# Warm-up matmuls at the head of the tensor engine's stream, with the constant tile that feeds them written first on GpSimd

A Trainium2 kernel in raw Bass, reviewed for correctness before it was run.

## The reference

~~~python
import numpy as np
import jax
import jax.numpy as jnp
def _softmax(x, axis=-1):
    return jax.nn.softmax(x, axis=axis)
def _gelu(x):
    return jax.nn.gelu(x, approximate=True)
def _silu(x):
    return jax.nn.silu(x)
def _sigmoid(x):
    return jax.nn.sigmoid(x)
def _layernorm(x, axis=-1, eps=1e-05):
    m = jnp.mean(x, axis=axis, keepdims=True)
    v = jnp.var(x, axis=axis, keepdims=True)
    return (x - m) / jnp.sqrt(v + eps)
def _scatter_add(tgt, idx, src, axis=0):
    return tgt.at[idx].add(src)
def _segment_sum(src, seg, n):
    return jax.ops.segment_sum(src, seg, n)
kernel_name = 'mk_adj_resnorm_d2_adj_r2_625ab3'
def setup_inputs(seed: int=0):
    np.random.seed(seed)
    _w = jnp.asarray
    def _rec_inputs():
        import jax
        import jax.numpy as jnp
        _gk = jax.random.key(seed)
        x = 7.22e-05 + 1 * jax.random.normal(jax.random.fold_in(_gk, 1), (8, 1024, 256), jnp.float32)
        _a = jax.random.bernoulli(jax.random.fold_in(_gk, 2), 0.015625, (8, 1024, 1024))
        _a = jnp.logical_or(_a, jnp.swapaxes(_a, -1, -2))
        _a = jnp.logical_or(_a, jnp.eye(1024, dtype=bool))
        _af = _a.astype(jnp.float32)
        _af = _af * jax.random.uniform(jax.random.fold_in(_gk, 3), (8, 1024, 1024), jnp.float32, 0.05, 1)
        adj = _af
        return (x, adj)
    x, adj = _rec_inputs()
    def _L0_gnn_setup():
        import jax, jax.numpy as jnp
        import numpy as np
        EPS_LN = 1e-05
        def hypergraph_conv(x, adj, W, b):
            N, C, _ = adj.shape
            H = (adj != 0).astype(x.dtype)
            w = adj.reshape(N, -1)[:, :C]
            xw = jnp.einsum('ncd,hd->nch', x, W)
            Dn = jnp.einsum('nce,ne->nc', H, w)
            Dn = jnp.where(Dn > 0, 1.0 / Dn, 0.0)
            Be = H.sum(axis=1)
            Be = jnp.where(Be > 0, 1.0 / Be, 0.0)
            m = Be[:, :, None] * jnp.einsum('nce,nch->neh', H, xw)
            out = Dn[:, :, None] * jnp.einsum('nce,neh->nch', H, m)
            return out + b
        def layer_norm(x, g, b):
            mu = jnp.mean(x, axis=-1, keepdims=True)
            var = jnp.var(x, axis=-1, keepdims=True)
            return (x - mu) * jax.lax.rsqrt(var + EPS_LN) * g + b
        key = jax.random.key(seed)
        ks = jax.random.split(key, 4)
        N, C, Din, Dh, Dout = (16, 512, 256, 512, 256)
        x = jax.random.normal(ks[0], (N, C, Din), dtype=jnp.float32)
        adj = jax.random.uniform(ks[1], (N, C, C), dtype=jnp.float32, minval=0.1, maxval=1.0)
        W1 = jax.random.normal(ks[2], (Dh, Din), dtype=jnp.float32) * (1.0 / np.sqrt(Din))
        b1 = jnp.zeros((Dh,), dtype=jnp.float32)
        gamma = jnp.ones((Dh,), dtype=jnp.float32)
        beta = jnp.zeros((Dh,), dtype=jnp.float32)
        W2 = jax.random.normal(ks[3], (Dout, Dh), dtype=jnp.float32) * (1.0 / np.sqrt(Dh))
        b2 = jnp.zeros((Dout,), dtype=jnp.float32)
        return {'x': x, 'adj': adj, 'W1': W1, 'b1': b1, 'gamma': gamma, 'beta': beta, 'W2': W2, 'b2': b2}
    _L0_gnn_all = _L0_gnn_setup()
    _L0_gnn_in = {k: v for k, v in _L0_gnn_all.items() if k in ('W1', 'b1', 'gamma', 'beta', 'W2', 'b2')}
    del _L0_gnn_all
    def _L1_gnn_setup():
        import jax, jax.numpy as jnp
        import numpy as np
        EPS = 1e-06
        key = jax.random.key(seed)
        k1, k2, k3 = jax.random.split(key, 3)
        B, N, F, O = (8, 2048, 256, 256)
        x = jax.random.normal(k1, (B, N, F), dtype=jnp.float32)
        adj = jax.random.uniform(k2, (B, N, N), dtype=jnp.float32)
        W = jax.random.normal(k3, (O, 2 * F), dtype=jnp.float32) * (1.0 / np.sqrt(2 * F))
        return {'x': x, 'adj': adj, 'W': W}
    _L1_gnn_all = _L1_gnn_setup()
    _L1_gnn_in = {k: v for k, v in _L1_gnn_all.items() if k in ('W',)}
    del _L1_gnn_all
    return {'x': x, 'adj': adj, 'L0_gnn_W1': _L0_gnn_in['W1'], 'L0_gnn_b1': _L0_gnn_in['b1'], 'L0_gnn_gamma': _L0_gnn_in['gamma'], 'L0_gnn_beta': _L0_gnn_in['beta'], 'L0_gnn_W2': _L0_gnn_in['W2'], 'L0_gnn_b2': _L0_gnn_in['b2'], 'L1_gnn_W': _L1_gnn_in['W']}
def reference(x, adj, L0_gnn_W1, L0_gnn_b1, L0_gnn_gamma, L0_gnn_beta, L0_gnn_W2, L0_gnn_b2, L1_gnn_W):
    import jax
    import jax.numpy as jnp
    def _L0_gnn_ref(x, adj, W1, b1, gamma, beta, W2, b2):
        import jax, jax.numpy as jnp
        import numpy as np
        EPS_LN = 1e-05
        def hypergraph_conv(x, adj, W, b):
            N, C, _ = adj.shape
            H = (adj != 0).astype(x.dtype)
            w = adj.reshape(N, -1)[:, :C]
            xw = jnp.einsum('ncd,hd->nch', x, W)
            Dn = jnp.einsum('nce,ne->nc', H, w)
            Dn = jnp.where(Dn > 0, 1.0 / Dn, 0.0)
            Be = H.sum(axis=1)
            Be = jnp.where(Be > 0, 1.0 / Be, 0.0)
            m = Be[:, :, None] * jnp.einsum('nce,nch->neh', H, xw)
            out = Dn[:, :, None] * jnp.einsum('nce,neh->nch', H, m)
            return out + b
        def layer_norm(x, g, b):
            mu = jnp.mean(x, axis=-1, keepdims=True)
            var = jnp.var(x, axis=-1, keepdims=True)
            return (x - mu) * jax.lax.rsqrt(var + EPS_LN) * g + b
        h = jax.nn.relu(hypergraph_conv(x, adj, W1, b1))
        h = layer_norm(h, gamma, beta)
        y = hypergraph_conv(h, adj, W2, b2)
        return y + x
    def _L1_gnn_ref(x, adj, W):
        import jax, jax.numpy as jnp
        import numpy as np
        EPS = 1e-06
        deg = jnp.sum(adj, axis=-1, keepdims=True)
        agg = jnp.einsum('bij,bjf->bif', adj, x) / jnp.maximum(deg, EPS)
        cat = jnp.concatenate([x, agg], axis=2)
        out = jnp.einsum('bnf,of->bno', cat, W)
        return jax.nn.relu(out)
    x = _layernorm(x + _L0_gnn_ref(x, adj, L0_gnn_W1, L0_gnn_b1, L0_gnn_gamma, L0_gnn_beta, L0_gnn_W2, L0_gnn_b2), axis=-1)
    x = _layernorm(x + _L1_gnn_ref(x, adj, L1_gnn_W), axis=-1)
    return x
_drawn_inputs = setup_inputs
def setup_inputs(seed=0):
    import zlib
    import numpy as np
    out = dict(_drawn_inputs(seed))
    spreads = {'L0_gnn_b1': (0.0, 0.1),
     'L0_gnn_gamma': (1.0, 0.2),
     'L0_gnn_beta': (0.0, 0.1),
     'L0_gnn_b2': (0.0, 0.1)}
    factors = {}
    for name, (base, spread) in spreads.items():
        noise = np.random.default_rng([zlib.crc32(name.encode()), seed]).standard_normal(out[name].shape)
        drawn = base * np.exp(spread * noise) if base else spread * noise
        out[name] = jnp.asarray(drawn.astype(out[name].dtype))
    for name, factor in factors.items():
        out[name] = (out[name] * factor).astype(out[name].dtype)
    return out
~~~

## The kernel before

This version passed the check below.

Parts that the change does not touch are left out, as marked.

~~~python
from contextlib import ExitStack
import concourse.bass as bass
from concourse import mybir
F32 = mybir.dt.float32
F32R = mybir.dt.float32r
BF16 = mybir.dt.bfloat16
ALU = mybir.AluOpType
ACT = mybir.ActivationFunctionType
P = 128
NORM_EPS = 1e-5
DEG_EPS = 1e-6
TINY = 1.1754944e-38
PRODUCT_BANKS = {
    "S1": (0, 1, 2, 3, 4, 5, 7, 6),
    "S2": (2, 3, 4, 5),
    "P": (0, 6, 2, 0, 6, 4, 2, 0),
    "M": (1, 7, 3, 1, 7, 5, 3, 1),
    "Q": (6, 7, 4, 5, 6, 7, 4, 5),
    "S3": (0, 1, 2, 3, 4, 5, 0, 1),
    "S4": (2, 3, 4, 5, 0, 1, 2, 3),
    "V": (4, 0, 2, 4, 0, 2, 4, 0),
    "VM": (5, 1, 3, 5, 1, 3, 5, 1),
    "L": (2, 3, 4, 5, 0, 1, 2, 3),
}
SPLIT = 4096.0
ROUND_DOWN = 1.0 - 0.5 / SPLIT
TRANSPOSE_BANKS = (6, 7)
N_BANKS = 8
Q_FIRST = 5
ROW_BANKS = (0, 1)
ROW_BEHIND = 2
T_SLOTS = 3
FIRST_DN_AT = (4, 6)
X1_SLOTS = 3
H_EARLY = 5
X1_IN_H = 6
DN_IN_Q = {5: (0,), 6: (1,)}
DN_BEFORE = {4: (4,), 5: (5,), 7: (6,)}
def graph_net(nc, x, adj, W1, b1, gamma, beta, W2, b2, WL, out):
    B, C, D = x.shape
    DH = W1.shape[0]
    NT = C // P
    ND = D // P
    NH = DH // P
    CH = 512
    NCH = C // CH
    assert NCH == 2 and NT == 8 and ND == 2 and NH == 4
    Q = 32
    NB = P // Q
    RB = C // NB
    assert RB == Q * NT
    DP = D + 2
    YP = 2 * D + 1
    NJ = NCH * NH
    NSQ = NCH * (NH - 1)
    BETWEEN = {1: ("gamma",), NT - 3: ("W1", "W1"), NT - 2: ("W2", "W2"), NT - 1: ("WL", "WL")}
    N_SIDE = TRANSPOSE_BANKS[0]
    set_of = {}
    def add_set(name, part):
        tb = TRANSPOSE_BANKS[0 if name == "bW2" else len(set_of) % 2]
        set_of[name, part] = tb, sum(other == tb for other, _ in set_of.values())
    for c in range(NT):
        add_set("adj", (c, 0))
        if c in BETWEEN:
            add_set(BETWEEN[c][0], 0)
        add_set("adj", (c, 1))
        if len(BETWEEN.get(c, ())) > 1:
            add_set(BETWEEN[c][1], 1)
    add_set("bW2", 0)
    setup_fills = [0] * N_SIDE + [sum(other == tb for other, _ in set_of.values()) for tb in TRANSPOSE_BANKS]
    setup_empties = [1] * N_SIDE + setup_fills[N_SIDE:]
    IN_B = 16 * NB
    OUT_0, OUT_B = 16 * (NT // 2), 16 * NB * (NT // 2)
    bank_of, nth = {}, {}
    fills = [0] * N_BANKS
    turn = [0]
    def add_job(stage, tile):
        if stage in PRODUCT_BANKS:
            bank = PRODUCT_BANKS[stage][tile]
        else:
            bank = TRANSPOSE_BANKS[turn[0] % 2]
            turn[0] += 1
        bank_of[stage, tile] = bank
        nth[stage, tile] = fills[bank]
        fills[bank] += 1
    for e in range(NT):
        add_job("S1", e)
    for j in range(NCH * ND):
        add_job("S2", j)
    for j in range(NJ):
        add_job("P", j)
        add_job("M", j)
    for i in range(NT):
        add_job("Q", i)
    for stage in ("S3", "S4"):
        for e in range(NT):
            add_job(stage, e)
    for i in range(NT + 1):
        if i < NT:
            add_job("TX", i)
        if i > 0:
            add_job("V", i - 1)
            add_job("VM", i - 1)
    for i in range(NT):
        add_job("L", i)
    ctx = ExitStack()
    with ctx:
# ... lines 108 to 126 left out
        w_row, _, _ = place("w_row", [P, C], F32)
        W1_high, _, _ = place("W1_high", [P, ND, DH], F32R)
        W1_low, _, _ = place("W1_low", [P, ND, DH], F32R)
        W1_cross, _, _ = place("W1_cross", [P, ND, DH], F32R)
        gW2T, _, _ = place("gW2T", [P, NH, D + 1], F32)
        WLT, _, _ = place("WLT", [P, ND, 2 * D], F32)
# ... lines 133 to 162 left out
        W1n, _, nxt = place("W1n", [P, NH, D], F32, m_hi_at)
        W2n, _, nxt = place("W2n", [P, ND, DH], F32, nxt)
        WLn, _, nxt = place("WLn", [P, ND, 2 * D], F32, nxt)
        beta_row, _, nxt = place("beta_row", [P, DH], F32, nxt)
        bW2_wide, _, nxt = place("bW2_wide", [P, ND, P], F32, nxt)
        gamma_n, _, nxt = place("gamma_n", [P, P], F32, nxt)
        mean_n, _, nxt = place("mean_n", [P, P], F32, nxt)
        assert nxt <= m_lo_at + 4 * NT * D and m_lo_at == m_hi_at + 4 * NT * D
        W2_mean, W2_sum = ssum_0[:, 0:D], ssum_0[:, D:2 * D]
        W1T, _, _ = place("W1T", [P, ND, DH], F32, xres_at)
        def col(n):
            return small[:, n, :]
# ... lines 175 to 181 left out
        psum = ctx.enter_context(nc.psum_tensor("bank", [P, N_BANKS, 512], F32))
        banks = [psum[:, n, :] for n in range(N_BANKS)]
        def sem(name):
            return ctx.enter_context(nc.semaphore(name))
# ... lines 186 to 198 left out
        rDn_dram = nc.dram_tensor("rDn_row", [C], F32)
# ... lines 200 to 206 left out
        relu_done, squared, squares_summed, msq_done = (
            sem(n) for n in ("relu_done", "squared", "squares_summed", "msq_done"))
        mean_ready, unit_ready, W2_summed, W2_mean_done, W2_centred = (
            sem(n) for n in ("mean_ready", "unit_ready", "W2_summed", "W2_mean_done", "W2_centred"))
        z_high_done, z_high_scaled, z_low_done, z_cross_done = (
            sem(n) for n in ("z_high_done", "z_high_scaled", "z_low_done", "z_cross_done"))
# ... lines 213 to 228 left out
        def bank(stage, tile):
            return banks[bank_of[stage, tile]]
        def full(stage, tile, b):
            n = bank_of[stage, tile]
# ... lines 233 to 245 left out
        def set_bank(name, part):
            return banks[set_of[name, part][0]]
        def fills_bank(ins, stage, tile):
            ins.then_inc(bank_full[bank_of[stage, tile]], 1)
        def empties_bank(ins, stage, tile):
            ins.then_inc(bank_empty[bank_of[stage, tile]], 1)
        def over_graphs(eng, graph):
            with eng.Fori(0, B - 1) as b:
                graph(b, True)
            graph(B - 1, False)
        def store_run(queue, t, a):
# ... lines 257 to 260 left out
        def _(sp):
# ... lines 262 to 264 left out
                        sp.wait_ge(*full("M", NJ - 1, b - 1))
                    elif j == NT // 2 - 1:
                        sp.wait_ge(*full("Q", NT - 1, b - 1))
                        sp.wait_ge(dn_ready, b * NT + len(DN_IN_Q))
                    for a in range(NB):
                        sp.dma_start(raw[a * Q:(a + 1) * Q, 2 * j:2 * j + 2, :],
                                     adj[b, a * RB + 2 * j * Q:a * RB + (2 * j + 2) * Q, :]
                                     .rearrange("(t r) e -> r t e", r=Q)).then_inc(raw_loaded[j], 16)
            def load_first_rows(t):
                sp.dma_start(raw[:, t, :], adj[0, t * P:(t + 1) * P, :]).then_inc(first_rows_loaded[t], 16)
            def load_first_x(j):
                sp.dma_start(x_in[:, 2 * j:2 * j + 2, :],
                             x[0, 2 * j * P:(2 * j + 2) * P, :].rearrange("(t p) d -> p t d", p=P))\
                  .then_inc(first_x_loaded[j], 16)
            def load_adjB(b, t):
                rows = adj[b, :, :].rearrange("(k t r) e -> t r k e", k=NB, t=NT)
                for a in range(NB):
                    sp.dma_start(adjB[a * Q:(a + 1) * Q, t, :, :], rows[t, :, :, a * RB:(a + 1) * RB])\
                      .then_inc(adjB_loaded[t], 16)
            def load_x(b):
                for a in range(NB):
                    sp.dma_start(x_in[a * Q:(a + 1) * Q, :, :],
                                 x[b, a * RB:(a + 1) * RB, :].rearrange("(t r) d -> r t d", r=Q)).then_inc(x_loaded, 16)
            def load_w(b):
                sp.dma_start(w_row[:, :], adj[b, 0, :].partition_broadcast(P)).then_inc(w_loaded, 16)
            load_first_rows(0)
            load_first_rows(1)
            load_first_x(1)
            load_first_rows(2)
            load_w(0)
            load_first_rows(3)
            load_first_x(2)
            load_first_rows(4)
            load_first_rows(5)
            load_first_x(3)
            load_first_rows(6)
            sp.dma_start(W1n[:, :, :], W1.rearrange("(t p) d -> p t d", p=P)).then_inc(W1_loaded, 16)
            load_first_rows(7)
            sp.dma_start(W2n[:, :, :], W2.rearrange("(t p) d -> p t d", p=P)).then_inc(W2_loaded, 16)
            sp.dma_start(beta_row[:, :], beta.partition_broadcast(P)).then_inc(beta_loaded, 16)
            sp.dma_start(WLn[:, :, :], WL.rearrange("(t p) d -> p t d", p=P)).then_inc(WL_loaded, 16)
            sp.dma_start(b2_row[:, :], b2.partition_broadcast(P)).then_inc(bias_loaded, 16)
            def graph(b, more, first):
                if more:
                    sp.wait_ge(*emptied("S2", NCH * ND - 1, b))
                    load_w(b + 1)
                    sp.wait_ge(xb_ready, b * NT + NT)
                    sp.wait_ge(x_split, b * NT + NT)
                    load_x(b + 1)
                    load_graph(b + 1)
                    for t in range(NT):
                        sp.wait_ge(H_ready, (b + 1) * NT + t + 1)
                        sp.wait_ge(dn_ready, (b + 1) * NT + t + 1)
                        load_adjB(b + 1, t)
                for j in range(NT // 2 if more else NT // 2 - 1):
                    sp.wait_ge(normed["o"], b * NT + 2 * j + 2)
                    if first:
                        sp.dma_start(out[b, 2 * j * P:(2 * j + 2) * P, :].rearrange("(t p) d -> p t d", p=P),
                                     xres[:, 2 * j:2 * j + 2, :]).then_inc(out_stored, 16)
                    else:
                        for a in range(NB):
                            sp.dma_start(out[b, a * RB + 2 * j * Q:a * RB + (2 * j + 2) * Q, :]
                                         .rearrange("(t r) d -> r t d", r=Q),
                                         xres[a * Q:(a + 1) * Q, 2 * j:2 * j + 2, :]).then_inc(out_stored, 16)
            graph(0, True, True)
            with sp.Fori(1, B - 1) as b:
                graph(b, True, False)
            graph(B - 1, False, False)
            for t in (NT - 2, NT - 1):
                sp.wait_ge(normed["o"], (B - 1) * NT + t + 1)
                for a in range(NB // 2):
                    store_run(sp, t, a)
            sp.wait_ge(out_stored, OUT_0 + OUT_B * (B - 2) + 16 * NB * (NT // 2 + 1))
        @block.gpsimd
        def _(pool):
            nc.gpsimd.memset(ident[:, :], 0.0).then_inc(ident_zero, 1)
            nc.gpsimd.memset(x_hi[:, :, D:DP].bitcast(F32), 1.0).then_inc(ones_ready, 1)
            nc.gpsimd.memset(eps_c, NORM_EPS).then_inc(eps_ready, 1)
            nc.gpsimd.memset(zero_c, 0.0).then_inc(zero_ready, 1)
            nc.gpsimd.memset(mean_n[:, :], 1.0 / DH).then_inc(mean_ready, 1)
            nc.gpsimd.memset(gW2T[:, :, D:D + 1], 1.0 / DH).then_inc(unit_ready, 1)
            pool.wait_ge(zero_ready, 1)
            pool.wait_ge(ident_zero, 1)
            nc.gpsimd.affine_select(out=ident[:, :], in_=ident[:, :], compare_op=ALU.not_equal, fill=1.0,
                                    base=0, pattern=[[-1, P]], channel_multiplier=1).then_inc(ident_ready, 1)
            def split_x(b):
                pool.wait_ge(x_hi_done, b)
                for t in range(NT):
                    nc.gpsimd.tensor_tensor(x_lo[:, t, :], x_in[:, t, :], x_hi[:, t, 0:D].bitcast(F32), ALU.subtract)\
                      .then_inc(x_split, 1)
            pool.wait_ge(W2T_scaled, NH // 2)
            for part in range(NH // 2):
                pool.wait_ge(*set_empty("W2", part))
            for k in range(1, NH):
                if k > 1:
                    pool.wait_ge(W2_summed, k - 1)
                nc.gpsimd.tensor_tensor(W2_sum, gW2T[:, 0, 0:D] if k == 1 else W2_sum, gW2T[:, k, 0:D], ALU.add)\
                  .then_inc(W2_summed, 1)
            pool.wait_ge(W2_mean_done, 1)
            for k in range(NH):
                nc.gpsimd.tensor_tensor(gW2T[:, k, 0:D], gW2T[:, k, 0:D], W2_mean, ALU.subtract).then_inc(W2_centred, 1)
            pool.wait_ge(bias_loaded, 16)
            pool.wait_ge(rDn_ready, 1)
            def residual(b):
                for t in range(NT):
                    nc.gpsimd.tensor_tensor(xres[:, t, :], x_in[:, t, :], x_in[:, t, :], ALU.add).then_inc(xb_part, 1)
                add_b2(b)
            def add_b2(b):
                for t in range(NT):
                    pool.wait_ge(xb_part, b * NT + t + 1)
                    nc.gpsimd.tensor_tensor(xres[:, t, :], xres[:, t, :], b2_row[:, :], ALU.add).then_inc(xb_ready, 1)
            add_b2(0)
            def shift_of(norm, which, rstd, shift, scaled, done, i, b):
                pool.wait_ge(rstd_done[norm], b * NT + i + 1)
                nc.gpsimd.tensor_tensor(shift[:, i:i + 1], mv[:, which, i, 0:1], rstd[:, i:i + 1], ALU.mult)                  .then_inc(scaled, 1)
                pool.wait_ge(scaled, b * NT + i + 1)
                nc.gpsimd.tensor_tensor(shift[:, i:i + 1], zero_c, shift[:, i:i + 1], ALU.subtract).then_inc(done, 1)
            def graph(b, more):
                for ch in range(NCH):
                    cols = slice(ch * CH, (ch + 1) * CH)
                    for d in range(ND):
                        pool.wait_ge(z_low_done, b * (NCH * ND) + ch * ND + d + 1)
                        nc.gpsimd.tensor_tensor(z_cross[:, d, cols], z_high[:, d, cols].bitcast(F32),
                                                z_low[:, d, cols].bitcast(F32), ALU.subtract).then_inc(z_cross_done, 1)
                for j in range(NJ):
                    if j % NH > 0:
                        pool.wait_ge(squared, b * NJ + j + 1)
                        if j % NH > 1:
                            pool.wait_ge(squares_summed, b * NSQ + j // NH * (NH - 1) + j % NH - 1)
                        nc.gpsimd.tensor_tensor(ssum[j // NH][:, :], ssum[j // NH][:, :], hpre[:, j % T_SLOTS, :], ALU.add)\
                          .then_inc(squares_summed, 1)
                for i in range(NT):
                    pool.wait_ge(q_hi_done, b * NT + i + 1)
                    nc.gpsimd.tensor_tensor(x_lo[:, i, :], q_f32[:, i % 2, :], x_hi[:, i, 0:D].bitcast(F32),
                                            ALU.subtract).then_inc(q_split, 1)
                for d in range(ND):
                    pool.wait_ge(WL_high_done, b * ND + d + 1)
                    nc.gpsimd.tensor_tensor(WL_low[:, d, :], WLT[:, d, :], WL_high[:, d, :].bitcast(F32),
                                            ALU.subtract).then_inc(WL_low_done, 1)
                for d in range(ND):
                    pool.wait_ge(WL_scaled, b * ND + d + 1)
                    pool.wait_ge(WL_low_done, b * ND + d + 1)
                    nc.gpsimd.tensor_tensor(WL_cross[d], WL_cross[d].bitcast(F32),
                                            WL_low[:, d, :].bitcast(F32).rearrange("p (a c) -> p a c", a=2),
                                            ALU.subtract).then_inc(WL_cross_done, 1)
                def take_x1_cross(i):
                    pool.wait_ge(*emptied("TX", i, b))
                    n = i % X1_SLOTS
                    nc.gpsimd.tensor_tensor(x1_cross[:, n, :], x1_high[n].bitcast(F32),
                                            x1_low[:, n, :].bitcast(F32), ALU.subtract).then_inc(x1_cross_done, 1)
                for i in range(NT):
                    if i in (NT - 3, NT - 2):
                        take_x1_cross(i - (NT - 3))
                    shift_of("1", 1, rstd_1, shift_1, mean_1_scaled, shift_1_done, i, b)
                for i in range(2, NT):
# ... lines 420 to 429 left out
        def _(act):
# ... lines 431 to 495 left out
            for e in range(NT):
                take_m_hi("S1", e, 0, e)
                if e == N_SIDE - 1:
                    act.wait_ge(*set_full("bW2", 0))
                    nc.scalar.activation(W2_mean, set_bank("bW2", 0)[:, D:2 * D], ACT.Copy).then_inc(W2_mean_done, 1)
# ... lines 501 to 504 left out
            def store_rDn(b):
                act.wait_ge(rDn_ready, b + 1)
                act.wait_ge(row_loaded, b * 16)
                act.dma_start(rDn_dram.rearrange("(t p) -> p t", p=P), rDn, allow_slow_non_contiguous=True).then_inc(row_stored, 16)
            def load_rDn_row(b):
                act.wait_ge(row_stored, b * 16)
                act.dma_start(w_row[:, :], rDn_dram[:].partition_broadcast(P)).then_inc(row_loaded, 16)
            for ch in range(NCH):
                act.wait_ge(row_full, ch + 1)
                nc.scalar.activation(w_row[:, ch * CH:(ch + 1) * CH], banks[ROW_BANKS[ch]][:, :], ACT.Copy)\
                  .then_inc(row_loaded, 16 // NCH)
            def graph(b, more):
# ... lines 517 to 616 left out
        def _(dve):
# ... lines 618 to 667 left out
            def build_HT_rows(k, b):
                dve.wait_ge(adjT_ready, (b - 1) * NT + NT)
                nc.vector.tensor_scalar(HT[:, k, :], adjT[:, k, :], 0.0, None, ALU.not_equal).then_inc(HT_ready, 1)
            for n in range(N_SIDE):
                nc.vector.memset(banks[n][:, 0:1], 0.0).then_inc(bank_empty[n], 1)
            def sum_bW2():
                dve.wait_ge(W2_loaded, 16)
                dve.wait_ge(beta_loaded, 16)
                dve.wait_ge(dn_ready, 3)
                for o in range(ND):
                    if o > 0:
                        dve.wait_ge(bW2_summed, o)
                    nc.vector.scalar_tensor_tensor(out=unread[:, 0:DH], in0=W2n[:, o, :], scalar=1.0,
                                                   in1=beta_row[:, :], op0=ALU.mult, op1=ALU.mult,
                                                   accum_out=bW2_c[:, o:o + 1]).then_inc(bW2_summed, 1)
# ... lines 683 to 692 left out
            def take_first_rBe():
                for e in range(N_SIDE):
                    dve.wait_ge(*full("S1", e, 0))
                nc.vector.tensor_scalar(be_safe[:, 0:N_SIDE], psum[:, 0:N_SIDE, D:D + 1].rearrange("p e c -> p (e c)"),
                                        1.0, None, ALU.max).then_inc(be_done, N_SIDE)
                dve.wait_ge(be_done, N_SIDE)
                nc.vector.reciprocal(rBe[:, 0:N_SIDE], be_safe[:, 0:N_SIDE]).then_inc(rBe_ready, N_SIDE)
            def take_W1_low(d):
                dve.wait_ge(W1_high_done, d + 1)
# ... lines 702 to 731 left out
            build_HT_columns(NT - 1)
            for e in range(2, N_SIDE):
                take_m_lo("S1", e, 0, e)
            sum_Dn(3, 0, unread, (first_rows_loaded[3], 16))
            for e in range(N_SIDE, NT):
                take_rBe(e, 0)
                sum_Dn(4 + e - N_SIDE, 0, unread, (first_rows_loaded[4 + e - N_SIDE], 16))
                take_m_lo("S1", e, 0, e)
            for t in range(4 + NT - N_SIDE, NT):
                sum_Dn(t, 0, unread, (first_rows_loaded[t], 16))
            build_rDn(0)
# ... lines 743 to 820 left out
                    empties_bank(nc.vector.scalar_tensor_tensor(
                        out=x1_low[:, n, :], in0=bank("TX", i)[:, 0:D], scalar=SPLIT,
                        in1=x1_cross[:, n, :].bitcast(F32), op0=ALU.mult, op1=ALU.subtract), "TX", i)
                dve.wait_ge(xb_ready, b * NT + NT)
                for i in range(NT + 1):
                    if i in (NT - 2, NT - 1):
                        take_x1_low(i - (NT - 2))
                    if i < NT:
                        dve.wait_ge(*full("S4", i, b))
                        empties_bank(nc.vector.scalar_tensor_tensor(
                            out=xres[:, i, :], in0=bank("S4", i)[:, 0:D], scalar=rDn[:, i:i + 1],
                            in1=xres[:, i, :], op0=ALU.mult, op1=ALU.add), "S4", i)
                    if i > 0:
                        inverse_root("1", std_1, rstd_1, i - 1, b)
                    if i < NT:
                        dve.wait_ge(*emptied("S4", i, b))
                        nc.vector.bn_stats(stats[:, i, :], xres[:, i, :]).then_inc(stats_done, 1)
                    if i < NT:
                        if more and 2 <= i < 2 + H_EARLY:
                            dve.wait_ge(stats_done, b * NT + i + 1)
                            build_H_tile(i - 2, b + 1)
                        else:
                            dve.drain()
                        nc.vector.bn_aggr(mv[:, 1, i, :], stats[:, i, :]).then_inc(var_done["1"], 1)
                take_x1_low(2)
                nc.vector.memset(yv[:, :, 2 * D:YP], 1.0).then_inc(y_ones, 1)
                if more:
                    build_rDn(b + 1)
                for i in range(NT):
                    dve.wait_ge(*full("VM", i, b))
                    dve.wait_ge(*emptied("V", i, b))
                    empties_bank(nc.vector.tensor_tensor(yv[:, i, 0:2 * D], yv[:, i, 0:2 * D], bank("VM", i)[:, :],
                                                         ALU.subtract), "VM", i)
                    if i + 3 < NT:
                        take_x1_low(i + 3)
                if more:
                    for c in range(H_EARLY, NT):
                        build_H_tile(c, b + 1)
                for i in range(NT + 1):
                    if i < NT:
                        dve.wait_ge(*full("L", i, b))
                        nc.vector.tensor_scalar(deg_safe[:, i:i + 1], bank("L", i)[:, D:D + 1], DEG_EPS, None,
                                                ALU.max).then_inc(deg_done, 1)
                    if i > 0:
                        inverse_root("o", std_o, rstd_o, i - 1, b)
                    if i < NT:
                        dve.wait_ge(deg_done, b * NT + i + 1)
                        nc.vector.reciprocal(rdeg[:, i:i + 1], deg_safe[:, i:i + 1]).then_inc(rdeg_done, 1)
                    if not more and i > 0:
                        centre("o", 2, xres[:, i - 1, :], rstd_o, i - 1, b)
                    if i < NT:
                        dve.wait_ge(rdeg_done, b * NT + i + 1)
                        empties_bank(nc.vector.scalar_tensor_tensor(
                            out=o_f32[:, i % 2, :], in0=bank("L", i)[:, 0:D], scalar=rdeg[:, i:i + 1],
                            in1=yv[:, i, 0:D], op0=ALU.mult, op1=ALU.add), "L", i)
                        dve.wait_ge(*emptied("L", i, b))
                        nc.vector.scalar_tensor_tensor(out=xres[:, i, :], in0=o_f32[:, i % 2, :], scalar=0.0,
                                                       in1=xres[:, i, :], op0=ALU.max, op1=ALU.add)\
                          .then_inc(sum_done, 1)
                        dve.wait_ge(sum_done, b * NT + i + 1)
                        moments("o", 2, xres[:, i, :], i, b)
                        if more:
                            transpose_blocks(i, b + 1)
                if more:
                    for e in range(NT):
                        build_HT_rows(e, b + 1)
                        if e >= 1:
                            take_rBe(e - 1, b + 1)
                            take_m_lo("S1", e - 1, b + 1, e - 1)
                    take_rBe(NT - 1, b + 1)
                    take_m_lo("S1", NT - 1, b + 1, NT - 1)
            over_graphs(dve, graph)
        @block.tensor
        def _(pe):
            mm = nc.tensor.matmul
            pe.wait_ge(ident_ready, 1)
            def transpose_four(name, part, four):
                tb, turn = set_of[name, part]
                if turn > 0:
                    pe.wait_ge(bank_empty[tb], turn)
                for j, src in enumerate(four):
                    last = nc.tensor.transpose(banks[tb][:, j * P:(j + 1) * P], src, ident[:, :])
                last.then_inc(bank_full[tb], 1)
            def tiled(stage, b, n_cols, ready, parts, operands, group=2, behind_k=None, before_last=None):
                def one(i, k):
                    for part in range(parts):
                        lhsT, rhs = operands(k, i, part)
                        last = mm(bank(stage, i)[:, 0:n_cols], lhsT, rhs, start=(k == 0 and part == 0),
                                  stop=(k == NT - 1 and part == parts - 1))
                    if k == NT - 1:
                        fills_bank(last, stage, i)
                for k in range(NT):
                    ready(k)
                    for i in range(group):
                        if k == 0:
                            pe.wait_ge(*free(stage, i, b))
                        one(i, k)
                    if behind_k:
                        behind_k(k)
                for i in range(group, NT):
                    if i == NT - 2 and before_last:
                        before_last()
                    pe.wait_ge(*free(stage, i, b))
                    for k in range(NT):
                        one(i, k)
            def H_columns(c, e):
                return H[:, c, e * P:(e + 1) * P]
            def s1_step(e, c, b):
                lhsT = H_columns(c, e)
                hi = (bank("S1", e)[:, 0:DP], lhsT, x_hi[:, c, :])
                lo = (bank("S1", e)[:, 0:D], lhsT, x_lo[:, c, :])
                for n, args in enumerate((hi, lo) if c < NT - 1 else (lo, hi)):
                    last = mm(*args, start=(c == 0 and n == 0), stop=(c == NT - 1 and n == 1))
                if c == NT - 1:
                    fills_bank(last, "S1", e)
            def transpose_adj(c, half):
                transpose_four("adj", (c, half), [raw[:, c, k * P:(k + 1) * P] for k in range(4 * half, 4 * half + 4)])
            def transpose_set(name, part):
                if name == "W1":
                    pe.wait_ge(W1_loaded, 16)
                    transpose_four("W1", part, [W1n[:, h, part * P:(part + 1) * P] for h in range(NH)])
                elif name == "WL":
                    pe.wait_ge(WL_loaded, 16)
                    transpose_four("WL", part, [WLn[:, o, (side * ND + part) * P:(side * ND + part + 1) * P]
                                                for side in range(2) for o in range(ND)])
                elif name == "W2":
                    pe.wait_ge(W2_loaded, 16)
                    transpose_four("W2", part, [W2n[:, o, k * P:(k + 1) * P]
                                                for k in (2 * part, 2 * part + 1) for o in range(ND)])
                elif name == "gamma":
                    pe.wait_ge(gamma_loaded, 32)
                    tb, turn = set_of["gamma", 0]
                    pe.wait_ge(bank_empty[tb], turn)
                    nc.tensor.transpose(banks[tb][:, 0:2 * NH], gamma_n[0:2 * NH, :], ident[0:2 * NH, 0:2 * NH])\
                      .then_inc(bank_full[tb], 1)
                else:
                    pe.wait_ge(bW2_wide_done, ND)
                    pe.wait_ge(mean_ready, 1)
                    pe.wait_ge(W2_summed, NH - 1)
                    tb, turn = set_of["bW2", 0]
                    pe.wait_ge(bank_empty[tb], turn)
                    mm(banks[tb][:, D:2 * D], mean_n[:, :], W2_sum, start=True, stop=True)
                    for o in range(ND):
                        last = nc.tensor.transpose(banks[tb][:, o * P:(o + 1) * P], bW2_wide[:, o, :], ident[:, :])
                    last.then_inc(bank_full[tb], 1)
            pe.wait_ge(ones_ready, 1)
            for c in range(NT):
                pe.wait_ge(first_rows_loaded[c], 16)
                transpose_adj(c, 0)
                if c == 0:
                    transpose_adj(c, 1)
                pe.wait_ge(H_ready, c + 1)
                pe.wait_ge(x_split, c + 1)
                for e in range(N_SIDE):
                    if c == 0:
                        pe.wait_ge(*free("S1", e, 0))
# ... lines 977 to 982 left out
                    s1_step(e, c, 0)
            for e in range(N_SIDE, NT):
                pe.wait_ge(*free("S1", e, 0))
                for c in range(NT):
                    if e == N_SIDE and c == NT - 3:
                        transpose_set("bW2", 0)
                    s1_step(e, c, 0)
            def make_row():
                pe.wait_ge(ones_set, 1)
                pe.wait_ge(diagonals_done, 1)
                for ch in range(NCH):
                    pe.wait_ge(*emptied("S1", ROW_BANKS[ch], 0))
                    mm(banks[ROW_BANKS[ch]][:, :], ones[:, :], diagonals[:, ch * 4:ch * 4 + 4, :],
                       start=True, stop=True).then_inc(row_full, 1)
            def graph(b, more, first=False):
                def s2_step(ch, k):
                    for d in range(ND):
# ... lines 1000 to 1002 left out
                        for n, m in enumerate((m_hi, m_lo)):
                            last = mm(bank("S2", job)[:, :], m[:, k, d * P:(d + 1) * P],
                                      HT[:, k, ch * CH:(ch + 1) * CH], start=(k == 0 and n == 0),
                                      stop=(k == NT - 1 and n == 1))
# ... lines 1007 to 1017 left out
                for j in range(NJ):
# ... lines 1019 to 1025 left out
                    for d in range(ND):
                        mm(bank("P", j)[:, :], W1_high[:, d, feats], z_high[:, d, nodes], start=(d == 0), stop=False)
                        last = mm(bank("P", j)[:, :], W1_low[:, d, feats], z_low[:, d, nodes],
                                  start=False, stop=(d == ND - 1))
                    fills_bank(last, "P", j)
# ... lines 1031 to 1033 left out
                    for d in range(ND):
                        last = mm(bank("M", j)[:, :], W1_cross[:, d, feats], z_cross[:, d, nodes],
                                  start=(d == 0), stop=(d == ND - 1))
                    fills_bank(last, "M", j)
                def take_product_Q(i):
# ... lines 1039 to 1044 left out
                    for k in range(NH):
                        mm(bank("Q", i)[:, 0:D + 1], hT[:, k, i * P:(i + 1) * P], gW2T[:, k, :],
                           start=(k == 0), stop=(k == NH - 1))
                    pe.wait_ge(squares_summed, b * NSQ + (ch + 1) * (NH - 1))
                    fills_bank(mm(bank("Q", i)[:, D + 1:D + 2], ssum[ch][:, n * P:(n + 1) * P], gW2T[:, 0, D:D + 1],
                                  start=True, stop=True), "Q", i)
                for i in range(Q_FIRST):
                    take_product_Q(i)
# ... lines 1053 to 1070 left out
                for i in range(NT):
# ... lines 1072 to 1074 left out
                    for d in range(ND):
                        part = slice(d * P, (d + 1) * P)
                        mm(bank("V", i)[:, :], x1_high[n][:, part], WL_high[:, d, :], start=(d == 0), stop=False)
                        last = mm(bank("V", i)[:, :], x1_low[:, n, part], WL_low[:, d, :],
                                  start=False, stop=(d == ND - 1))
                    fills_bank(last, "V", i)
                    pe.wait_ge(*free("VM", i, b))
                    pe.wait_ge(x1_cross_done, b * NT + i + 1)
                    for d in range(ND):
                        last = mm(bank("VM", i)[:, :], x1_cross[:, n, d * P:(d + 1) * P], WL_cross[d],
                                  start=(d == 0), stop=(d == ND - 1))
                    fills_bank(last, "VM", i)
# ... lines 1087 to 1091 left out
                if more:
                    pe.wait_ge(x_split, (b + 1) * NT + NT)
                    for e in range(NT):
                        pe.wait_ge(*free("S1", e, b + 1))
                        for c in range(NT):
                            if e == 0:
                                pe.wait_ge(H_ready, (b + 1) * NT + c + 1)
                            s1_step(e, c, b + 1)
            graph(0, True, True)
            with pe.Fori(1, B - 1) as b:
                graph(b, True)
            graph(B - 1, False)
_INS = ['x', 'adj', 'L0_gnn_W1', 'L0_gnn_b1', 'L0_gnn_gamma', 'L0_gnn_beta', 'L0_gnn_W2', 'L0_gnn_b2', 'L1_gnn_W']
def kernel(**inputs):
# ... lines 1106 to 1111 left out
    for name in _INS:
        a = _np.ascontiguousarray(inputs[name])
        arrays[f"in_{name}_dram"] = a
        args.append(nc.dram_tensor(f"in_{name}_dram", a.shape, _mybir.dt.from_np(a.dtype), kind="ExternalInput").ap())
    shape = inputs['x'].shape
    args.append(nc.dram_tensor("out_0_dram", shape, _mybir.dt.from_np(_np.dtype('float32')),
# ... lines 1118 to 1122 left out
~~~

## The change

The tensor engine would otherwise sit idle while the first rows of `adj` and `x` arrive, and its clock is throttled until it has been busy for a few microseconds. The change issues `IDLE_PRODUCTS = 7` throwaway fp32 products of `mean_n` with itself, so that the array is busy before the first transposes. Their result goes to the last quarter of bank `N_SIDE - 1`, columns that the first S1 product does not use. The memset of `mean_n` becomes the first GpSimd instruction, so the products can begin almost at once.

~~~diff
--- before.py
+++ after.py
@@ -26,8 +26,9 @@
 ROUND_DOWN = 1.0 - 0.5 / SPLIT
 TRANSPOSE_BANKS = (6, 7)
 N_BANKS = 8
 Q_FIRST = 5
+IDLE_PRODUCTS = 7
 ROW_BANKS = (0, 1)
 ROW_BEHIND = 2
 T_SLOTS = 3
 FIRST_DN_AT = (4, 6)
@@ -336,13 +337,13 @@
                     store_run(sp, t, a)
             sp.wait_ge(out_stored, OUT_0 + OUT_B * (B - 2) + 16 * NB * (NT // 2 + 1))
         @block.gpsimd
         def _(pool):
+            nc.gpsimd.memset(mean_n[:, :], 1.0 / DH).then_inc(mean_ready, 1)
             nc.gpsimd.memset(ident[:, :], 0.0).then_inc(ident_zero, 1)
             nc.gpsimd.memset(x_hi[:, :, D:DP].bitcast(F32), 1.0).then_inc(ones_ready, 1)
             nc.gpsimd.memset(eps_c, NORM_EPS).then_inc(eps_ready, 1)
             nc.gpsimd.memset(zero_c, 0.0).then_inc(zero_ready, 1)
-            nc.gpsimd.memset(mean_n[:, :], 1.0 / DH).then_inc(mean_ready, 1)
             nc.gpsimd.memset(gW2T[:, :, D:D + 1], 1.0 / DH).then_inc(unit_ready, 1)
             pool.wait_ge(zero_ready, 1)
             pool.wait_ge(ident_zero, 1)
             nc.gpsimd.affine_select(out=ident[:, :], in_=ident[:, :], compare_op=ALU.not_equal, fill=1.0,
@@ -892,8 +893,11 @@
             over_graphs(dve, graph)
         @block.tensor
         def _(pe):
             mm = nc.tensor.matmul
+            pe.wait_ge(mean_ready, 1)
+            for _ in range(IDLE_PRODUCTS):
+                mm(banks[N_SIDE - 1][:, 3 * P:4 * P], mean_n[:, :], mean_n[:, :], start=True, stop=True)
             pe.wait_ge(ident_ready, 1)
             def transpose_four(name, part, four):
                 tb, turn = set_of[name, part]
                 if turn > 0:
~~~

## The check

The check is the build for the chip, then a run in the instruction-level simulator with its race detector on. The run must end, and the outputs must be finite and agree with the reference within bounds. The ways it can end:

A. it passes
B. a data race: two accesses to the same memory (SBUF, PSUM or DRAM) that nothing orders, a PSUM bank conflict among them
C. a semaphore race: a wait that different increments can meet, or an increment or clear that is not ordered with a wait and can change what the wait sees
D. deadlock or hang: instructions wait on each other for ever, whether the build finds the cycle, the simulator stops, or the run times out
E. NaN or inf turns up in an output or on the way
F. wrong values: finite, but they differ from the reference by more than the check allows
G. a read of memory that was never written or still holds another tile's data, or an access out of bounds
H. the build refuses the kernel: no space, an operand or instruction that the hardware rules do not allow, or a check of the builder such as low-precision accumulation
I. the chip stops the program with an error

## The review, before the run

**PSUM bank 5, the doubtful place.** `N_SIDE = TRANSPOSE_BANKS[0]` is 6, so the new products write `banks[5][:, 384:512]` on all 128 partitions. The only wait before them is `pe.wait_ge(mean_ready, 1)`, which GpSimd's first instruction satisfies.

VectorE also writes bank 5 during set-up: `for n in range(N_SIDE): nc.vector.memset(banks[n][:, 0:1], 0.0).then_inc(bank_empty[n], 1)`. With n = 5 it writes column 0 of the same bank, on the same four quadrants.

In the old version PE first touched bank 5 at S1 with e = 5, after `pe.wait_ge(*free("S1", e, 0))`. That wait needs the memset's increment, because `setup_empties` is 1 for banks 0 to 5. The new products come before that wait, and no wait visible on VectorE before the memset depends on PE. Neither order is enforced.

**Do they meet in time?** GpSimd's memset covers 128 elements per partition, so PE can start within a few hundred nanoseconds. Assuming several passes per fp32 product, seven products of 128 columns on a cold array last roughly 3 µs. VectorE's six one-column memsets appear to stand at the head of its stream, after definitions. At about 60 to 150 ns each, the sixth lands within the first microsecond, inside the PE burst.

**Do disjoint columns save it?** By bytes, column 0 and columns 384 to 511 do not overlap. The Trainium skill's PSUM page says the unit is bank × 32-partition quadrant: a TensorE write against a VectorE write collides even at disjoint columns, and the chip does not arbitrate. A checker that looks for PSUM bank conflicts should report this pair; one that compares bytes alone would not. Banks 6 and 7 get no memset, so only the choice of bank creates the exposure.

**Other accesses to bank 5.** S1 with e = 5 follows in PE order and opens with `start=(c == 0 and n == 0)`, which clears the bank's bits and overwrites columns 0 to 257. S2 later writes all 512 columns with its own start. Readers wait on `full(...)`, whose increment comes from a later PE instruction. The leftover finite values in columns 384 to 511 reach no visible reader. Safe.

**`mean_n`.** It is written once, by the moved memset, and PE waits for it. It shares space with `m_hi`/`m_lo`, which are filled from S1 results. Those follow the idle products on PE, so the reuse is ordered. The bW2 product still finds its value. Safe.

**Semaphores.** `mean_ready` receives one increment, and both PE waits ask for 1. The idle products increment nothing, so every `bank_full` and `bank_empty` count is unchanged. `ident_zero`, `ones_ready`, `eps_ready`, `zero_ready` and `unit_ready` keep one increment each; only the order on GpSimd moved. No cycle appears, since the moved memset waits for nothing.

**`ident`.** `affine_select` still waits for `ident_zero` and `zero_ready`, and the transposes still wait for `ident_ready`. Safe.

**Build rules.** Both operands are F32 [128, 128] tiles in SBUF, the output is 128 fp32 columns within one bank, and `start=True, stop=True` closes each group. `N_SIDE` is defined in the enclosing function. Safe.

**Numerics.** Each product is 128/512², which is finite and discarded. The real outputs are arithmetically unchanged.

The least trust belongs to `mm(banks[N_SIDE - 1][:, 3 * P:4 * P], ...)` beside the memset of `banks[5][:, 0:1]`. Every other suspicion is closed by a line of code; this one rests only on column disjointness.

A 0.29, B 0.64, C 0.01, D 0.01, E 0.01, F 0.01, G 0.01, H 0.01, I 0.01

Forecast: B

## The result

The version failed with a data race.

~~~text
PsumBankConflict: PSUM bank conflict (core 0): DVE WRITE(bank) and the earlier PE WRITE(bank) both use PSUM bank 5, partitions 0-31, and nothing orders them: the earlier instruction is PE instruction #7 and engine DVE is only synchronized with PE instructions through #0. Two engines may not access one 2048-byte PSUM bank within the same 32-partition quadrant at the same time, reads included and whether or not their bytes overlap (here partitions 0-127 on PE and 0-127 on DVE): the bank is one single-ported RAM per partition and the hardware does not arbitrate. On trn2 the NEFF runs to completion and NRT reports TRAINIUM_NC_ERROR_TYPE_PSUM_COLLISION (NRT_EXEC_COMPLETED_WITH_ERR, code 1004), a colliding read can return corrupted data and a colliding Activation or DVE write is mostly dropped; measured for every pairing of a PE write, an Activation read or write and a DVE read or write in one block, clean across quadrants and across banks. Order the two with a semaphore wait, or put them on different banks. (neuron-cc's scheduler fences such pairs, in a pass concourse does not run; Tile serializes the accesses to each PSUM bank.)
Prior Instruction I-2865 :  PE Matmult out=[dt.float32@bank_set+2944:[[4096, 128], [1, 128]]] in=[dt.float32@mean_n_95_set:[[128, 128], [1, 128]], dt.float32@mean_n_95_set:[[128, 128], [1, 128]]] start_tensor_calc=True stop_tensor_calc=True tile_size=(128, 128) tile_position=(0, 0) 
Current Instruction I-1718 : DVE Memset out=[dt.float32@bank_set+2560:[[4096, 128], [1, 1]]] mode=Const constant=0  update:S[bank_empty5]++1
~~~

## The repair

A later version passed the same check. Against the failing version:

~~~diff
--- before.py
+++ after.py
@@ -890,19 +890,19 @@
                             take_m_lo("S1", e - 1, b + 1, e - 1)
                     take_rBe(NT - 1, b + 1)
                     take_m_lo("S1", NT - 1, b + 1, NT - 1)
             over_graphs(dve, graph)
         @block.tensor
         def _(pe):
             mm = nc.tensor.matmul
             pe.wait_ge(mean_ready, 1)
             for _ in range(IDLE_PRODUCTS):
-                mm(banks[N_SIDE - 1][:, 3 * P:4 * P], mean_n[:, :], mean_n[:, :], start=True, stop=True)
+                mm(banks[TRANSPOSE_BANKS[1]][:, 0:P], mean_n[:, :], mean_n[:, :], start=True, stop=True)
             pe.wait_ge(ident_ready, 1)
             def transpose_four(name, part, four):
                 tb, turn = set_of[name, part]
                 if turn > 0:
                     pe.wait_ge(bank_empty[tb], turn)
                 for j, src in enumerate(four):
                     last = nc.tensor.transpose(banks[tb][:, j * P:(j + 1) * P], src, ident[:, :])
                 last.then_inc(bank_full[tb], 1)
             def tiled(stage, b, n_cols, ready, parts, operands, group=2, behind_k=None, before_last=None):
~~~

## Why

The fault is the choice of bank in `mm(banks[N_SIDE - 1][:, 3 * P:4 * P], mean_n[:, :], mean_n[:, :], start=True, stop=True)`. `N_SIDE` is `TRANSPOSE_BANKS[0]`, which is 6, so the seven products write bank 5, columns 384 to 511, on all 128 partitions.

VectorE writes that bank during set-up: `for n in range(N_SIDE): nc.vector.memset(banks[n][:, 0:1], 0.0).then_inc(bank_empty[n], 1)`. The trip with n = 5 writes column 0 of bank 5, also on 128 partitions. The offsets in the message agree: 5 × 512 = 2560 is the memset's start, and 2560 + 384 = 2944 is the product's.

Before the change, PE first reached bank 5 at S1 with e = 5, behind `pe.wait_ge(*free("S1", e, 0))`. That wait takes in the memset's increment, since `setup_empties` is 1 for banks 0 to 5. The memset therefore came before any PE write.

The new products stand ahead of that wait in PE's stream. Their only wait is `pe.wait_ge(mean_ready, 1)`, which GpSimd meets and which says nothing about VectorE. In the other direction, the message states that DVE "is only synchronized with PE instructions through #0". So neither engine waits for the other, and the checker reports the pair.

The disjoint columns do not help. The message says the rule holds "whether or not their bytes overlap", because the bank is one single-ported RAM per partition.

The repair changes one line, to `mm(banks[TRANSPOSE_BANKS[1]][:, 0:P], ...)`, which is bank 7. The set-up memsets stop at bank 5, so VectorE has no priming write there. By the assignment of sets, `("adj", (0, 0))` goes to bank 6 and `("adj", (0, 1))` to bank 7, as its first fill.

That first fill is a PE transpose set, later in PE's own stream. Its last transpose raises `bank_full[7]`, the semaphore that `set_full` is meant to make readers wait on. A reader that waits on it is ordered after the idle products too, because matmuls complete in program order. The four transposes also overwrite all 512 columns, so the discarded values do not survive.

This is a cure and not a silencing: the products and the memset no longer share a bank, and the later accesses to bank 7 are ordered by waits the kernel already had. Some of the reading code on ScalarE and VectorE is left out, so for those lines the passing run is the evidence.

The move of the `mean_n` memset to the head of GpSimd's stream, the `mean_ready` wait and the count of seven are all kept by the repair. They are not at fault, although the early memset lets the products start sooner. Changing the columns from `3 * P:4 * P` to `0:P` is not needed to remove the conflict.

Another repair would be to keep bank 5 and put `pe.wait_ge(bank_empty[N_SIDE - 1], 1)` before the products (not run). It would order the memset first, at the cost of making PE wait for VectorE.

The evidence does not settle whether the two writes overlap in time. It also does not settle exactly which of the seven products is "PE instruction #7", since how waits are counted is not shown.

## On a chip

It could do harm on a chip if the two writes overlap in time: the Trainium skill's page "PSUM — Partial Sum Buffer" reports that a TensorE write against a VectorE write on one bank and quadrant, disjoint columns included, raises `PSUM_COLLISION`, ends the run with status 1004 and mostly drops the VectorE write. A dropped zero in column 0 of bank 5 would itself probably be harmless, because S1 with e = 5 opens with `start` and overwrites that column, so the expected damage is the error status. Whether they overlap in this kernel was not run on a chip.

## The review in hindsight

The review was right, and the deciding step was to turn `N_SIDE - 1` into bank 5 and set it against the `memset` loop over `range(N_SIDE)`. It then noticed that "The new products come before that wait", meaning `free("S1", e, 0)`, which had ordered the memset before PE's first write of bank 5. The message confirms both instructions and both column ranges.

There is one real flaw. The review kept 0.29 for a pass because "one that compares bytes alone would not" report the pair. The description of the check already counts "a PSUM bank conflict among them" under data races, so that doubt could have been closed by reading it.

The paragraph "Do they meet in time?" was also not needed for the verdict. The message objects that "nothing orders them", whatever the estimated durations, and the memset's place in VectorE's stream could not be seen.

## What to carry to other kernels

When throwaway or warm-up work is put at the head of an engine's stream, list every other engine's set-up access to the same PSUM bank, reads and writes alike, including one-column priming memsets. Disjoint columns do not separate two engines: the unit is bank and 32-partition quadrant. Work placed ahead of an existing wait loses the order which that wait gave. For the bank chosen, check that each other engine's access in the same quadrants is ordered with the throwaway work, for example behind a wait for an increment raised on completion by a later matmul or transpose of the tensor engine, or itself waited for by the tensor engine before the throwaway work. For bank 7 here the first transpose set raises one, though some of the readers' code is left out.
